# A change to a kernel

A Trainium2 kernel in raw Bass. Each change is traced through the code before it is run; then its result is given, and at the end why.

## The inputs

From the reference program:

~~~python
kernel_name = 'mk_seq_preln_d1_jaxref_r8_5503c7'
~~~

The reference program's inputs, by name, type and shape:

~~~text
L0_attn_x: float32 [8, 512, 256]
L0_attn_Wq: float32 [256, 256]
L0_attn_Wk: float32 [256, 256]
L0_attn_Wv: float32 [256, 256]
L0_attn_Wo: float32 [256, 256]
L0_attn_lambda_q1: float32 [8]
L0_attn_lambda_k1: float32 [8]
L0_attn_lambda_q2: float32 [8]
L0_attn_lambda_k2: float32 [8]
L0_attn_gamma: float32 [16]
L0_ffn_w1: float32 [682, 256]
L0_ffn_w3: float32 [682, 256]
L0_ffn_w2: float32 [256, 682]
~~~

## The kernel

This version passes the check below. Parts that the changes do not touch are left out, as marked.

~~~python
from contextlib import ExitStack
import numpy as np
import concourse.bass as bass
from concourse import mybir
F32, BF16, F16 = mybir.dt.float32, mybir.dt.bfloat16, mybir.dt.float16
ALU = mybir.AluOpType
ACT = mybir.ActivationFunctionType
AX = mybir.AxisListType
B, T, E = 8, 512, 256
H, HD = 16, 8
VD = 2 * HD
P = 128
NT = T // P
EC = E // P
HIDDEN = int(2 * E * 4 / 3)
HB = 114
NB = -(-HIDDEN // HB)
HPAD = HB * NB
QUADS = 2 * H // 4
SLOTS = 8
ROWS = 32
BLOCK = ROWS // (HD // 2)
SHIFT_ROW = 6
LAMBDA_INIT = 0.8 - 0.6 * float(np.exp(-0.3 * 12))
EPS = 1e-5
ROOT_VD = float(VD) ** 0.5
SQUARE_MAX = 2.0 ** 62 * (1 - 2.0 ** -20)
MEAN_MAX = 2.0 ** 124 * (1 - 2.0 ** -18)
SCALE = HD ** -0.5
HALF_SUM = 2.0 ** 15
ROW_SUM = 2.0 ** 9
SHIFT_UNIT = 2.0 ** 14
FLOOR = 1e-30
PASSES = ((0, 0), (0, 1), (1, 0))
Q_BLOCKS = ((0, 1, 2), (2, 1, 1))
K_BLOCKS = ((0, 2, 2), (1, 1, 1))
PV_SLOTS = (0, 2, 4, 6)
TILES = 16 * QUADS
JOBS = {}
def _place(t, *job):
    JOBS.setdefault(t, []).append(job)
X1T_LAG = 1
AT_LAG = 2
X1T_AT = (7, 8)
QK_AT = (9, 11, 13, 15)
AT_AT = (18, 19)
OP_AT = (21, 23)
X2T_AT = (31, 33)
A_AT = (35, 39, 43, 47, 53, 59)
B_AT = (37, 41, 45, 51, 55, 61)
DN_AT = (3, 4, 5, 6)
V_AT = (29, 62)
LN1_AT = (1, 3, 4)
LN2_AT = (23, 27, 28)
ROPE_AT = {13: (0, 6), 18: (6, 11), 20: (11, 14), 24: (14, 16)}
CAST_AT = {18: (0, 1), 24: (2, 3)}
for _c in range(EC):
    _place(X1T_AT[_c], "pre", "X1T", _c)
for _j, _t in enumerate(QK_AT):
    _place(_t, "pre", "QK", _j)
for _h in range(2):
    _place(V_AT[_h], "pre", "V", _h)
for _k in range(QUADS):
    _place(8 * _k + 1, "att", "OT", _k)
    _place(8 * _k + 2, "att", "MT", _k)
for _n in range(2):
    _place(AT_AT[_n], "post", "AT", _n)
    _place(OP_AT[_n], "post", "OP", _n)
    _place(X2T_AT[_n], "post", "X2T", _n)
for _m in range(NB):
    _place(A_AT[_m], "post", "A", _m)
    _place(B_AT[_m], "post", "B", _m)
for _n in range(NT):
    _place(DN_AT[_n], "down", "DN", _n)
LAST_JOBS = {}
for _t, _jobs in JOBS.items():
    for _cat, _name, _n in _jobs:
        _t2 = {"A": 35 + 2 * _n, "B": 37 + 2 * _n, "DN": 14 + _n}.get(_name, _t)
        LAST_JOBS.setdefault(_t2, []).append((_cat, _name, _n))
def jobs_at(t, i):
    return (LAST_JOBS if i == B else JOBS).get(t, ())
ORDER = [job for t in sorted(JOBS) for job in JOBS[t]]
HELD = {"S": 1.0, "ST": 0.9, "OT": 1.5, "MT": 1.4, "X1T": 1.6, "QK": 1.4, "V": 1.4, "AT": 2.5, "OP": 1.5, "X2T": 2.5, "A": 2.5,
        "B": 1.5, "DN": 1.5}
POOL_OF = {}
SHARED = (0, 1, 2, 3, 4, 5, 6)
def _banks():
    free = [0.0] * 7
    for _ in range(4):
        bank = {}
        for t in range(8 * QUADS):
            k, m = t // 8, t % 8
            items = ([("S", 16 * ((k + 2) % QUADS) + 2 * m + j) for j in range(2)] + [("ST", 16 * k + 2 * m + j) for j in range(2)]
                     + [job[1:] for job in JOBS.get(t, ())])
            for name, n in items:
                x = min(POOL_OF.get(name, SHARED), key=lambda x: free[x])
                bank[name, n] = x
                free[x] = t + HELD[name] + (0.4 * (n % 2) if name in ("S", "ST") else 0)
        free = [f - 8 * QUADS for f in free]
    return bank
BANK = _banks()
PRE_USED = {("X1T", c): c for c in range(EC)} | {("QK", j): 2 + j for j in range(4)} | {("V", h): 6 + h for h in range(2)}
POST_USED = ({("AT", n): n for n in range(2)} | {("OP", n): 2 + n for n in range(2)} | {("X2T", n): 4 + n for n in range(2)}
             | {("A", m): 6 + 2 * m for m in range(NB)} | {("B", m): 7 + 2 * m for m in range(NB)})
NPRE, NPOST = len(PRE_USED), len(POST_USED)
def job_batch(cat, name, k, i):
    if cat == "pre":
        return i + 1, k
    if cat == "post":
        return i - 1, k
    if cat == "down":
        return i - 2, k
    if name == "OT":
        return (i, k - 2) if k >= 2 else (i - 1, k + 6)
    return (i, k + 1) if k < 7 else (i + 1, 0)
def wait(eng, sem, value):
    if value > 0:
        eng.wait_ge(sem, value)
def build(nc, x, wqk, wv, wo, w1, w3, w2, rope, ident_in, pads, lam_in, gamma_in, out):
    with ExitStack() as ctx:
        def sb(name, shape, dt):
            return ctx.enter_context(nc.sbuf_tensor(name, shape, dt))
        def pb(name, shape, dt):
            return ctx.enter_context(nc.psum_tensor(name, shape, dt))
        def sem(name):
            return ctx.enter_context(nc.semaphore(name))
        scratch = [nc.dram_tensor(f"stack_{s}", [2 * H, ROWS, T], F16).ap() for s in "qk"]
        ident = sb("ident", [P, P], F32)
        identh = sb("identh", [P, P], F16)
        ones = sb("ones", [P, P], F32)
# ... lines 131 to 135 left out
        unscale = sb("unscale", [P, 4], F32)
        upscale = sb("upscale", [P, 4], F32)
        qk_l1 = sb("qk_l1", [P, 2], F32)
# ... lines 139 to 148 left out
        abs_sums = sb("abs_sums", [P, 5], F32)
        scales = sb("scales", [P, 3], F32)
# ... lines 151 to 153 left out
        out_scale = sb("out_scale", [P, 1], F32)
# ... lines 155 to 159 left out
        x_res = sb("x_res", [P, NT, E], F32)
# ... lines 161 to 163 left out
        raw = sb("raw", [P, 4, T], F32)
# ... lines 165 to 178 left out
        o_in = sb("o_in", [P, 8], F32)
        o_rms = sb("o_rms", [P, 8], F32)
        o_rms_in = sb("o_rms_in", [P, 8], F32)
        attn = sb("attn", [P, NT, E], F32)
        attnT = sb("attnT", [P, EC, T], F32)
        attn_parts = attnT[:, :, :].rearrange("p c t -> p (c t)").bitcast(F16).rearrange("p (a c t) -> p a c t", a=2, c=EC)
        x2 = sb("x2", [P, NT, E], F32)
        x2n = attnT[:, :, :].rearrange("p c (n e) -> p (c n) e", e=E)
        stats = [sb(f"stats{n}", [P, NT, 6], F32) for n in (1, 2)]
        mean_var = [sb(f"mean_var{n}", [P, NT, 2], F32) for n in (1, 2)]
        var_eps = [sb(f"var_eps{n}", [P, NT], F32) for n in (1, 2)]
        neg_mean = [sb(f"neg_mean{n}", [P, NT], F32) for n in (1, 2)]
        rstd = [sb(f"rstd{n}", [P, NT], F32) for n in (1, 2)]
# ... lines 192 to 203 left out
        banks = [pb(f"bank{n}", [P, T], F32) for n in range(7)]
        o_bank = pb("o_bank", [P, T], F32)
        ld_x = sem("ld_x")
        ld_xres = sem("ld_xres")
        ld_w = {n: sem(f"ld_{n}") for n in ("ident", "qk", "rope", "vo", "tern", "small", "pads")}
        scr_written = sem("scr_written")
        stack_loaded = [sem(f"stack_loaded{q}") for q in range(QUADS)]
        shift_loaded = [sem(f"shift_loaded{n}") for n in range(2)]
        out_stored = sem("out_stored")
        consts = sem("consts")
        abs_done = sem("abs_done")
        scale_ready = sem("scale_ready")
        setup = sem("setup")
        lam_sum = sem("lam_sum")
        lam_exp = sem("lam_exp")
# ... lines 219 to 222 left out
        qk_unit = sem("qk_unit")
        qk_split = sem("qk_split")
        wo_scaled = sem("wo_scaled")
        vo_unit = sem("vo_unit")
# ... lines 227 to 233 left out
        pre_ready, mt_ready, ot_ready, post_ready, down_ready = (
            sem(n) for n in ("pre_ready", "mt_ready", "ot_ready", "post_ready", "down_ready"))
        pre_used, mt_used, ot_used, post_used, down_used = (
            sem(n) for n in ("pre_used", "mt_used", "ot_used", "post_used", "down_used"))
# ... lines 238 to 259 left out
        QK_READY = 2
        OUT_STEPS = 10
        CASTS, ROPE = 4, 16
        def rope_count(b, n):
            return ROPE * (b - 1) + 2 + n
# ... lines 265 to 278 left out
        def max_slot(m, j):
            return 2 * (1 - m % 2) + j
# ... lines 281 to 290 left out
        def bank_number(name, n, b):
            if b == B - 1 and name == "X2T":
                return n
            if b == B - 1 and name in ("A", "B"):
                return 2 + (2 * n + "AB".index(name)) % 5
            return BANK[name, n]
        def job_bank(name, n, b):
            return banks[bank_number(name, n, b)]
        x_v = x.rearrange("b (n p) e -> b p n e", p=P)
        out_v = out.rearrange("b (n p) e -> b p n e", p=P)
        block = ctx.enter_context(nc.Block())
        @block.sync
        def _(sp):
            def load_x(b, dst, done):
                sp.dma_start(dst[:, :, :], x_v[b]).then_inc(done, 16)
            def write_part(side, part):
                rows = scratch[side].rearrange("h (f c a) t -> (h f) c (a t)", c=BLOCK // 2, a=2)
                first, step, count = (Q_BLOCKS, K_BLOCKS)[side][part]
                src = parts[:, side, part].rearrange("p a t -> p (a t)")
                sp.dma_start(rows[:, first:first + step * (count - 1) + 1:step],
                             src.unsqueeze(1).to_broadcast([P, count, 2 * T])).then_inc(scr_written, 16)
            def write_parts(side, b):
                if side == 0:
                    for q in range(QUADS):
                        wait(sp, stack_loaded[q], 32 * b)
                sp.wait_ge(rope_step, rope_count(b, 8 if side == 0 else 16))
                for part in range(2):
                    write_part(side, part)
            def load_stack(b, q):
                if q == 0:
                    sp.wait_ge(scr_written, 64 * b + 64)
                if q == QUADS - 1:
                    wait(sp, st_ready, 128 * b)
                for side, dst in enumerate((q_stack, k_stack)):
                    src = scratch[side].rearrange("(g s) r t -> g (s r) t", s=4)
                    sp.dma_start(dst[:, q, :], src[q]).then_inc(stack_loaded[q], 16)
            def load_shift(b, q):
                sp.wait_ge(mt_used, 8 * b + q + 1)
                for slot in range(4):
                    row = ROWS * slot + SHIFT_ROW
                    sp.dma_start(q_stack[row:row + 2, q, :],
                                 max_rows[2 * slot:2 * slot + 2, q % 2, :]).then_inc(shift_loaded[q % 2], 16)
            def iteration(i, att, pre, post, down):
                if pre and not post:
                    sp.wait_ge(ln_out[0], 4)
                if pre:
                    load_x(i + 1, x_pre, ld_x)
                if att and post:
                    load_stack(i, 7)
                if post:
                    wait(sp, post_used, NPOST * (i - 1))
                    load_x(i - 1, x_res, ld_xres)
                for k in range(QUADS):
                    if down and k == 1:
                        sp.wait_ge(down_used, NT * (i - 1))
                        sp.dma_start(out_v[i - 2], x2[:, :, :]).then_inc(out_stored, 16)
                    if att and k < 7:
                        load_shift(i, k + 1)
                    if pre:
                        if k == 2:
                            write_parts(0, i + 1)
                        if k == 3:
                            write_parts(1, i + 1)
                        if k == 4:
                            for q in range(4):
                                load_stack(i + 1, q)
                        if k == 5:
                            load_stack(i + 1, 4)
                        if k == 6:
                            load_stack(i + 1, 5)
                        if k == 7:
                            load_shift(i + 1, 0)
                if pre:
                    load_stack(i + 1, 6)
            load_x(0, x_pre, ld_x)
            sp.dma_start(ident[:, :], ident_in).then_inc(ld_w["ident"], 16)
            sp.dma_start(wqk_raw, wqk.rearrange("(c p) j m -> p c j m", p=P)).then_inc(ld_w["qk"], 16)
            sp.dma_start(cos_sin[:, :, :], rope.rearrange("a p t -> p a t")).then_inc(ld_w["rope"], 16)
            sp.dma_start(lam_v[:, :, :], lam_in.partition_broadcast(P)).then_inc(ld_w["small"], 16)
            sp.dma_start(gcol[:, :], gamma_in).then_inc(ld_w["small"], 16)
            for w, src in enumerate((w1, w3)):
                sp.dma_start(w13_raw[:, w], src.rearrange("(c p) h -> p c h", p=P)).then_inc(ld_w["tern"], 16)
            sp.dma_start(w2_raw, w2.rearrange("(m p) e -> p m e", p=HB)).then_inc(ld_w["tern"], 16)
            sp.dma_start(wv_raw, wv.rearrange("(c p) e -> p c e", p=P)).then_inc(ld_w["vo"], 16)
            sp.dma_start(wo_raw, wo.rearrange("(c p) e -> p c e", p=P)).then_inc(ld_w["vo"], 16)
            for side in range(2):
# ... lines 377 to 379 left out
            for done, value, side, part in ((cast_done, 2, 0, 0), (cast_done, 4, 1, 0), (rope_step, 2, 0, 1),
                                            (first_rope, 14, 1, 1)):
                sp.wait_ge(done, value)
                write_part(side, part)
            sp.wait_ge(ld_w["pads"], 32)
            for q in range(QUADS):
                load_stack(0, q)
            load_shift(0, 0)
            iteration(0, True, True, False, False)
            iteration(1, True, True, True, False)
            for i in range(2, B - 1):
                iteration(i, True, True, True, True)
            iteration(B - 1, True, False, True, True)
            iteration(B, False, False, True, True)
            iteration(B + 1, False, False, False, True)
            sp.wait_ge(out_stored, 16 * B)
        @block.tensor
        def _(pe):
            last_on_bank = {}
            def take_bank(name, n, b):
                x = bank_number(name, job_slot.get((name, n), n), b)
                if x in last_on_bank:
                    used, value = released(*last_on_bank[x])
                    wait(pe, used, value)
                last_on_bank[x] = (name, n, b)
                return banks[x]
# ... lines 406 to 436 left out
            def transpose_tiles(d, src, idn):
                for n in range(NT):
                    t = pe.transpose(d[:, n * P:n * P + P], src(n), idn)
                return t
# ... lines 441 to 501 left out
            def iteration(i, att, pre, post, down):
                for t in range(8 * QUADS):
                    k, m = t // 8, t % 8
                    if k + 2 < QUADS and att:
                        scores(i, k + 2, m)
                    if k + 2 >= QUADS and pre:
                        scores(i + 1, k + 2 - QUADS, m)
                    if att:
                        transposed_scores(i, k, m)
                    if m in PV_SLOTS and (att if k else post):
                        values(*((i, k - 1) if k else (i - 1, QUADS - 1)), PV_SLOTS.index(m))
                    for cat, name, n in jobs_at(t, i):
                        if runs(cat, name, n, att, pre, post, down):
                            b, q = job_batch(cat, name, n, i)
                            dense(name, q, b)
            pe.wait_ge(ld_w["ident"], 16)
            pe.wait_ge(consts, 6)
            for c in range(EC):
                dense("X1T", c, 0)
            pe.wait_ge(qk_abs, 1)
            for c in range(EC):
                mm = pe.matmul(banks[2][:, :], ones[:, :], raw[:, c, :], start=(c == 0), stop=(c == EC - 1))
            mm.then_inc(qk_sum_ready, 1)
            for j in range(4):
                pe.wait_ge(qk_split, 2 if j < 2 else 4)
                dense("QK", j, 0)
            pe.wait_ge(abs_done, 6)
            pe.matmul(banks[3][:, 0:5], ones[:, :], abs_sums[:, 0:5], start=True, stop=True).then_inc(scale_ready, 1)
            pe.wait_ge(vo_split, 2)
            for h in range(2):
                dense("V", h, 0)
            pe.wait_ge(setup, 1)
            for m in range(SLOTS):
                scores(0, 0, m)
# ... lines 536 to 556 left out
            def copy_x1T(b, c):
                act.wait_ge(pre_ready, NPRE * b + PRE_USED["X1T", c] + 1)
                act.copy(xhT[:, 0, c, :], banks[BANK["X1T", c]][:, :]).then_inc(xh_high, 1)
            def copy_raw(b, j):
                act.wait_ge(pre_ready, NPRE * b + PRE_USED["QK", j] + 1)
                if b > 0:
                    act.wait_ge(rope_step, rope_count(b, 0))
                act.copy(raw[:, j, :], banks[BANK["QK", j]][:, :]).then_inc(pre_used, 1)
            def copy_v(b, h):
                act.wait_ge(pre_ready, NPRE * b + PRE_USED["V", h] + 1)
                wait(act, pv_done, 32 * (b - 1))
                act.activation(v_sb[:, b % 2, 2 * h:2 * h + 2, :, 0:VD],
                               banks[BANK["V", h]][:, :].rearrange("p (n h e) -> p n h e", n=2, h=H), ACT.Copy,
                               scale=unscale[:, 0:1]).then_inc(pre_used, 1)
            def copy_o(b, q):
                act.wait_ge(pv_done, 32 * b + 4 * q + 4)
                wait(act, ot_ready, 8 * b + q)
                act.copy(o_sb[:, :], o_bank[:, :]).then_inc(o_copied, 1)
# ... lines 575 to 592 left out
            def copy_attnT(b, c):
                act.wait_ge(post_ready, NPOST * b + POST_USED["AT", c] + 1)
                act.copy(attn_parts[:, 0, c, :], banks[BANK["AT", c]][:, :]).then_inc(attn_high, 1)
            def x2_high(b, c):
                act.wait_ge(post_ready, NPOST * b + POST_USED["X2T", c] + 1)
                act.copy(x2T[:, 0, c, :], job_bank("X2T", c, b)[:, :]).then_inc(x2h_done, 1)
            def tanh(b, m):
                act.wait_ge(post_ready, NPOST * b + POST_USED["A", m] + 1)
                if m >= 2:
                    act.wait_ge(post_used, NPOST * b + POST_USED["A", m - 2] + 1)
                act.activation(th[:, m % 2, :], job_bank("A", m, b)[0:HB, :], ACT.Tanh,
                               scale=half[0:HB, 0:1]).then_inc(tanh_done, 1)
            def g_high(b, m):
                act.wait_ge(post_used, NPOST * b + POST_USED["B", m] + 1)
                act.copy(gT[:, 0, m, :], g[:, m % 2, :]).then_inc(ghi_done, 1)
            def iteration(i, att, pre, post, down):
                for t in range(8 * QUADS):
                    k, m = t // 8, t % 8
                    if m == 3 and (att if k < 7 else pre):
                        copy_max_rows(*job_batch("att", "MT", k, i))
                    if m == 7 and (att if k else post):
                        copy_o(*((i, k - 1) if k else (i - 1, QUADS - 1)))
                    for cat, name, n in jobs_at(t - 1, i):
                        if not runs(cat, name, n, att, pre, post, down):
                            continue
                        if name == "X1T":
                            copy_x1T(i + 1, n)
                        elif name == "QK":
                            copy_raw(i + 1, n)
                        elif name == "V":
                            copy_v(i + 1, n)
                        elif name == "AT":
                            copy_attnT(i - 1, n)
                        elif name == "X2T":
                            x2_high(i - 1, n)
                        elif name == "A":
                            tanh(i - 1, n)
                    if att:
                        if t == SLOTS and i == 0:
                            act.wait_ge(ternary, 3)
                            act.wait_ge(vo_split, 4)
                        exps(i, k, m)
                    if pre:
                        for n in CAST_AT.get(t, ()):
                            cast_part(i + 1, n)
                    for cat, name, n in jobs_at(t - 1, i):
                        if name == "B" and post:
                            g_high(i - 1, n)
# ... lines 641 to 665 left out
        def _(dve):
            def row_maxima(b, q, m):
                for j in range(2):
                    dve.wait_ge(s_ready, 128 * b + 16 * q + 2 * m + j + 1)
                    dve.tensor_reduce(row_max[:, q % 2, m // 2, max_slot(m, j):max_slot(m, j) + 1], banks[BANK["S", 16 * q + 2 * m + j]][:, :], AX.X,
                                      ALU.max).then_inc(s_used, 1)
            def split_max_high(b, q):
                dve.wait_ge(s_used, 128 * b + 16 * q + 16)
                wait(dve, mt_ready, 8 * b + q)
                dve.tensor_scalar(max_parts[:, :, :, 0], row_max[:, q % 2], -1.0 / SHIFT_UNIT, None,
                                  ALU.mult).then_inc(max_hi, 1)
            def split_max_low(b, q):
                dve.wait_ge(max_hi, 8 * b + q + 1)
                dve.scalar_tensor_tensor(out=max_parts[:, :, :, 1], in0=row_max[:, q % 2], scalar=-1.0 / SHIFT_UNIT,
                                         in1=max_parts[:, :, :, 0], op0=ALU.mult,
                                         op1=ALU.subtract).then_inc(max_split, 1)
            def o_view(q):
                return banks[BANK["OT", (q + 2) % 8]][:, :].rearrange("p (n s e) -> p n s e", n=NT, s=4)
            def out_recip(b, q):
                dve.wait_ge(ot_ready, 8 * b + q + 1)
                wait(dve, ot_used, 8 * b + q)
                dve.reciprocal(o_recip[:, :, :], o_view(q)[:, :, :, VD]).then_inc(o_recip_done, 1)
            def out_scale_heads(b, q):
                dve.wait_ge(o_recip_done, 8 * b + q + 1)
                wait(dve, o_step, OUT_STEPS * (8 * b + q - 2) + 2)
                dve.tensor_tensor(o_scaled[:, q % 2], o_view(q)[:, :, :, 0:VD],
                                  o_recip[:, :, :].unsqueeze(3).to_broadcast([P, NT, 4, VD]), ALU.mult).then_inc(ot_used, 1)
            def ln_stats(s, src, b, tiles=range(NT)):
                for n in tiles:
                    dve.bn_stats(stats[s][:, n, :], src[:, n, :]).then_inc(ln_step[s], 1)
            def ln_stats_written(s, b):
                wait(dve, ln_out[s], 4 * b)
                dve.wait_ge(ln_step[s], 8 * b + 4)
            def ln_aggregate(s, b):
                for n in range(NT):
                    dve.bn_aggr(mean_var[s][:, n, :], stats[s][:, n, :]).then_inc(ln_step[s], 1)
            def xh_low(b, c):
                dve.wait_ge(xh_high, 2 * b + c + 1)
                dve.tensor_tensor(xhT[:, 1, c, :], banks[BANK["X1T", c]][:, :], xhT[:, 0, c, :],
                                  ALU.subtract).then_inc(pre_used, 1)
            def attn_low(b, c):
                dve.wait_ge(attn_high, 2 * b + c + 1)
                dve.tensor_tensor(attn_parts[:, 1, c, :], banks[BANK["AT", c]][:, :], attn_parts[:, 0, c, :],
                                  ALU.subtract).then_inc(post_used, 1)
            def residual(b, h):
                dve.wait_ge(post_ready, NPOST * b + POST_USED["OP", h] + 1)
                if h == 0:
                    dve.wait_ge(ld_xres, 16 * b + 16)
                    wait(dve, out_stored, 16 * b)
                dve.scalar_tensor_tensor(out=x2[:, 2 * h:2 * h + 2, :],
                                         in0=banks[BANK["OP", h]][:, :].rearrange("p (n e) -> p n e", n=2),
                                         scalar=unscale[:, 1:2], in1=x_res[:, 2 * h:2 * h + 2, :], op0=ALU.mult,
                                         op1=ALU.add).then_inc(post_used, 1)
            def x2_low(b, c):
                dve.wait_ge(x2h_done, 2 * b + c + 1)
                dve.tensor_tensor(x2T[:, 1, c, :], job_bank("X2T", c, b)[:, :], x2T[:, 0, c, :],
                                  ALU.subtract).then_inc(post_used, 1)
            def gate_a(b, m):
                dve.wait_ge(post_used, NPOST * b + POST_USED["A", m])
                dve.wait_ge(tanh_done, NB * b + m + 1)
                dve.scalar_tensor_tensor(out=gate[:, :], in0=th[:, m % 2, :], scalar=1.0,
                                         in1=job_bank("A", m, b)[0:HB, :], op0=ALU.add,
                                         op1=ALU.mult).then_inc(post_used, 1)
            def gate_b(b, m):
                dve.wait_ge(post_used, NPOST * b + POST_USED["A", m] + 1)
                dve.wait_ge(post_ready, NPOST * b + POST_USED["B", m] + 1)
                wait(dve, glo_done, NB * b + max(m - 1, 0))
                dve.scalar_tensor_tensor(out=g[:, m % 2, :], in0=gate[:, :], scalar=0.125,
                                         in1=job_bank("B", m, b)[0:HB, :], op0=ALU.mult,
                                         op1=ALU.mult).then_inc(post_used, 1)
            def finish(b, n):
                dve.wait_ge(down_ready, NT * b + n + 1)
                dve.scalar_tensor_tensor(out=x2[:, n, :], in0=banks[BANK["DN", n]][:, 0:E], scalar=out_scale[:, 0:1],
                                         in1=x2[:, n, :], op0=ALU.mult, op1=ALU.add).then_inc(down_used, 1)
            def iteration(i, att, pre, post, down):
                for t in range(8 * QUADS):
                    k, m = t // 8, t % 8
                    if att if k < 7 else pre:
                        b, q = job_batch("att", "MT", k, i)
                        if m == 0:
                            split_max_high(b, q)
                        if m == 1:
                            split_max_low(b, q)
                    if m == 2 and (att if k >= 2 else post):
                        out_recip(*job_batch("att", "OT", k, i))
                        out_scale_heads(*job_batch("att", "OT", k, i))
                    if pre:
                        if t == LN1_AT[0]:
                            dve.wait_ge(ld_x, 16 * (i + 1) + 16)
                        if LN1_AT[0] <= t < LN1_AT[0] + 2:
                            ln_stats(0, x_pre, i + 1, [2 * (t - LN1_AT[0]), 2 * (t - LN1_AT[0]) + 1])
                        if t == LN1_AT[1]:
                            ln_aggregate(0, i + 1)
                        for cat, name, n in jobs_at(t - X1T_LAG, i):
                            if name == "X1T":
                                xh_low(i + 1, n)
                    if post:
                        for cat, name, n in jobs_at(t - AT_LAG, i):
                            if name == "AT":
                                attn_low(i - 1, n)
                        for h in range(2):
                            if t == OP_AT[h] + 1:
                                residual(i - 1, h)
                            if t == OP_AT[h] + 2:
                                dve.wait_ge(post_used, NPOST * (i - 1) + POST_USED["OP", h] + 1)
                                ln_stats(1, x2, i - 1, [2 * h, 2 * h + 1])
                        if t == LN2_AT[1]:
                            ln_aggregate(1, i - 1)
                        for cat, name, n in jobs_at(t - 2, i):
                            if name == "X2T":
                                x2_low(i - 1, n)
                            if name == "A":
                                gate_a(i - 1, n)
                        for cat, name, n in jobs_at(t - 1, i):
                            if name == "B":
                                gate_b(i - 1, n)
                    if down:
                        for cat, name, n in jobs_at(t - 1, i):
                            if name == "DN":
                                finish(i - 2, n)
                    if t == LN1_AT[1] - 1 and pre:
                        ln_stats_written(0, i + 1)
                    if t == LN2_AT[1] - 1 and post:
                        ln_stats_written(1, i - 1)
                    if k + 2 < QUADS and att:
                        row_maxima(i, k + 2, m)
                    if k + 2 >= QUADS and pre:
                        row_maxima(i + 1, k + 2 - QUADS, m)
            dve.memset(ones[:, :], 1.0).then_inc(consts, 1)
            dve.memset(minus_half[:, :], -0.5).then_inc(consts, 1)
            dve.memset(eps[:, :], EPS).then_inc(consts, 1)
            dve.memset(v_sb[:, :, :, :, VD:VD + 1], ROOT_VD).then_inc(consts, 1)
            dve.memset(o_bank[:, :], 0.0).then_inc(consts, 1)
            dve.memset(abs_sums[:, 0:5], 0.0).then_inc(abs_done, 1)
            dve.wait_ge(ld_w["ident"], 16)
            dve.tensor_copy(identh[:, :], ident[:, :]).then_inc(consts, 1)
# ... lines 802 to 808 left out
            dve.wait_ge(lam_sum, 2)
            dve.tensor_reduce(lam_s[:, :], lam_p[:, :, :], AX.X, ALU.add).then_inc(lam_sum, 1)
            def split_high(rawv, high, n, done):
                dve.tensor_scalar(high, rawv, upscale[:, n:n + 1], None, ALU.mult).then_inc(done, 1)
            def split_low(rawv, high, low, n, done):
                dve.scalar_tensor_tensor(out=low, in0=rawv, scalar=upscale[:, n:n + 1], in1=high, op0=ALU.mult,
                                         op1=ALU.subtract).then_inc(done, 1)
            for c in range(EC):
                xh_low(0, c)
            dve.wait_ge(ld_w["qk"], 16)
            dve.wait_ge(qk_sum_ready, 1)
            dve.tensor_reduce(qk_l1[:, :], banks[2][:, :].rearrange("p (s n) -> p s n", s=2), AX.X, ALU.max).then_inc(qk_unit, 1)
            dve.wait_ge(qk_unit, 1)
            dve.tensor_scalar(unscale[:, 2:4], qk_l1[:, :], 1.0 / ROW_SUM, FLOOR, ALU.mult, ALU.max).then_inc(qk_unit, 1)
            dve.wait_ge(qk_unit, 2)
            dve.reciprocal(upscale[:, 2:4], unscale[:, 2:4]).then_inc(qk_unit, 1)
            dve.scalar_tensor_tensor(out=exp_scale[:, :], in0=unscale[:, 2:3], scalar=SCALE, in1=unscale[:, 3:4],
                                     op0=ALU.mult, op1=ALU.mult).then_inc(exp_scaled, 1)
            dve.wait_ge(qk_unit, 3)
            for side in range(2):
                rawv, high, low = (v[:, :, 2 * side:2 * side + 2, :] for v in (wqk_raw, wqk_parts[:, 0], wqk_parts[:, 1]))
# ... lines 830 to 844 left out
                dve.tensor_reduce(abs_sums[:, w:w + 1], w13_raw[:, w].rearrange("p c h -> p (c h)"), AX.X, ALU.add,
                                  apply_absolute_value=True).then_inc(abs_done, 1)
            dve.tensor_reduce(abs_sums[0:HB, 2:3], w2_raw.rearrange("p m e -> p (m e)"), AX.X, ALU.add,
                              apply_absolute_value=True).then_inc(abs_done, 1)
            dve.wait_ge(ld_w["rope"], 16)
            cos, sin = cos_sin[:, 0, :], cos_sin[:, 1, :]
            for side, room in enumerate((x2, x_res)):
                even, odd, rot = raw[:, 2 * side, :], raw[:, 2 * side + 1, :], roped_even[:, side, :]
                odd_sin, even_sin = (room[:, 2 * n:2 * n + 2, :].rearrange("p n e -> p (n e)") for n in range(2))
                dve.wait_ge(pre_used, PRE_USED["QK", 2 * side] + 1)
                dve.tensor_tensor(rot, even, cos, ALU.mult).then_inc(first_rope, 1)
                dve.tensor_tensor(even_sin, even, sin, ALU.mult).then_inc(first_rope, 1)
                dve.wait_ge(pre_used, PRE_USED["QK", 2 * side + 1] + 1)
                dve.tensor_tensor(odd_sin, odd, sin, ALU.mult).then_inc(first_rope, 1)
                dve.wait_ge(first_rope, 6 * side + 3)
                dve.tensor_tensor(odd, odd, cos, ALU.mult).then_inc(first_rope, 1)
                dve.tensor_tensor(rot, rot, odd_sin, ALU.subtract).then_inc(first_rope, 1)
                dve.wait_ge(first_rope, 6 * side + 4)
                dve.tensor_tensor(odd, even_sin, odd, ALU.add).then_inc(first_rope, 1)
            for a in range(2):
                v = roped_even[:, 1, :] if a == 0 else raw[:, 3, :]
                dve.wait_ge(cast_done, 2 + a + 1)
                dve.tensor_tensor(parts[:, 1, 1, a, :], v, parts[:, 1, 0, a, :], ALU.subtract).then_inc(first_rope, 1)
            dve.wait_ge(scale_ready, 1)
            dve.tensor_scalar(unscale[:, 0:2], banks[3][:, 3:5], 1.0 / HALF_SUM, FLOOR, ALU.mult, ALU.max).then_inc(vo_unit, 1)
            dve.wait_ge(vo_unit, 1)
            dve.reciprocal(upscale[:, 0:2], unscale[:, 0:2]).then_inc(vo_unit, 1)
            dve.wait_ge(vo_unit, 2)
            split_high(wv_raw, wv_parts[:, 0], 0, vo_split)
            dve.wait_ge(vo_split, 1)
            split_low(wv_raw, wv_parts[:, 0], wv_parts[:, 1], 0, vo_split)
            dve.wait_ge(lam_exp, 1)
            dve.tensor_scalar(neg_lam[:, :], lam_e[:, 1:2], -LAMBDA_INIT, None, ALU.add).then_inc(lam_done, 1)
            dve.wait_ge(lam_done, 1)
            dve.tensor_tensor(neg_lam[:, :], neg_lam[:, :], lam_e[:, 0:1], ALU.subtract).then_inc(lam_done, 1)
            dve.tensor_scalar(scales[:, :], banks[3][:, 0:3], 1.0 / (HIDDEN * E), None, ALU.mult).then_inc(setup, 1)
            dve.wait_ge(setup, 1)
            dve.tensor_scalar(half[:, :], scales[:, :], 0.5, None, ALU.mult).then_inc(setup, 1)
            dve.tensor_scalar(neg_half[:, :], scales[:, :], -0.5, None, ALU.mult).then_inc(setup, 1)
            dve.tensor_tensor(s13[:, :], scales[:, 0:1], scales[:, 1:2], ALU.mult).then_inc(setup, 1)
            dve.wait_ge(setup, 4)
            dve.scalar_tensor_tensor(out=out_scale[:, :], in0=s13[:, :], scalar=4.0, in1=scales[:, 2:3],
                                     op0=ALU.mult, op1=ALU.mult).then_inc(setup, 1)
            for w, (rawv, dst) in enumerate(((w13_raw[:, 0].rearrange("p c h -> p (c h)"), t13[:, 0].rearrange("p c h -> p (c h)")),
                                             (w13_raw[:, 1].rearrange("p c h -> p (c h)"), t13[:, 1].rearrange("p c h -> p (c h)")),
                                             (w2_raw.rearrange("p m e -> p (m e)"), t2[:, :, :].rearrange("p m e -> p (m e)")))):
                rows, n = rawv.shape
                wait(dve, ternary, w)
                dve.tensor_scalar(below[0:rows, 0:n], rawv, neg_half[0:rows, w:w + 1], None, ALU.is_lt).then_inc(setup, 1)
                dve.wait_ge(setup, 6 + w)
                dve.scalar_tensor_tensor(out=dst, in0=rawv, scalar=half[0:rows, w:w + 1], in1=below[0:rows, 0:n],
                                         op0=ALU.is_gt, op1=ALU.subtract).then_inc(ternary, 1)
# ... lines 897 to 913 left out
        def _(pool):
            def rope_ops(b, first, last):
                for n in range(first, last):
                    pool.wait_ge(rope_step, rope_count(b, n))
                    rotate_and_split(b, n)
# ... lines 919 to 939 left out
            def wait_apart(sem, value):
                pool.wait_ge(sem, value)
                pool.sem_inc(seen, 1)
            def layer_norm(s, src, dst, b):
                pool.wait_ge(ln_step[s], 8 * b + 8)
                pool.tensor_tensor(var_eps[s][:, :], mean_var[s][:, :, 1], eps[:, 0:NT], ALU.add).then_inc(ln_center[s], 1)
                pool.tensor_scalar(neg_mean[s][:, :], mean_var[s][:, :, 0], -1.0, None, ALU.mult).then_inc(ln_center[s], 1)
                pool.wait_ge(ln_center[s], 2 * b + 2)
                pool.tensor_tensor(rstd[s][:, :], var_eps[s][:, :], minus_half[:, 0:NT], ALU.pow).then_inc(ln_rstd[s], 1)
                if s == 0:
                    wait(pool, pre_ready, NPRE * (b - 1) + 2)
                    wait(pool, glo_done, NB * (b - 2))
                wait_apart(ln_rstd[s], b + 1)
                for n in range(NT):
                    pool.tensor_scalar(dst[:, n, :], src[:, n, :], neg_mean[s][:, n:n + 1], rstd[s][:, n:n + 1],
                                       ALU.add, ALU.mult).then_inc(ln_out[s], 1)
            def out_normalise(b, q):
                step = OUT_STEPS * (8 * b + q)
                heads = o_scaled[:, q % 2].rearrange("p n (a j) e -> p n a j e", j=2)
                squares = o_sq[:, :, :, :].rearrange("p n a e -> p (n a) e")
                if q == 0 and b == 0:
                    pool.wait_ge(lam_done, 2)
                wait_apart(ot_used, 8 * b + q + 1)
                pool.tensor_scalar(o_mul[:, :, :, :], heads[:, :, :, 1], neg_lam[:, 0:1], None, ALU.mult).then_inc(o_step, 1)
                pool.wait_ge(o_step, step + 1)
                pool.tensor_tensor(o_diff[:, :, :, :], heads[:, :, :, 0], o_mul[:, :, :, :], ALU.add).then_inc(o_step, 1)
                wait_apart(o_step, step + 2)
                pool.tensor_scalar(o_sq[:, :, :, :], o_diff[:, :, :, :], SQUARE_MAX, -SQUARE_MAX, ALU.min,
                                   ALU.max).then_inc(o_step, 1)
                pool.wait_ge(o_step, step + 3)
                pool.tensor_tensor(o_sq[:, :, :, :], o_sq[:, :, :, :], o_sq[:, :, :, :], ALU.mult).then_inc(o_step, 1)
                pool.wait_ge(o_step, step + 4)
                pool.tensor_tensor(o_sum[:, :, :], squares[:, :, 0:8], squares[:, :, 8:16], ALU.add).then_inc(o_step, 1)
                pool.wait_ge(o_step, step + 5)
                pool.tensor_tensor(o_sum[:, :, 0:4], o_sum[:, :, 0:4], o_sum[:, :, 4:8], ALU.add).then_inc(o_step, 1)
                pool.wait_ge(o_step, step + 6)
                pool.tensor_tensor(o_sum[:, :, 0:2], o_sum[:, :, 0:2], o_sum[:, :, 2:4], ALU.add).then_inc(o_step, 1)
                pool.wait_ge(o_step, step + 7)
                pool.tensor_tensor(o_sum[:, :, 0], o_sum[:, :, 0], o_sum[:, :, 1], ALU.add).then_inc(o_step, 1)
                pool.wait_ge(o_step, step + 8)
                pool.tensor_tensor(o_ms[:, :], o_sum[:, :, 0], eps[:, :], ALU.add).then_inc(o_step, 1)
                pool.wait_ge(o_step, step + 9)
                pool.tensor_tensor(o_rms[:, :], o_ms[:, :], minus_half[:, :], ALU.pow).then_inc(o_step, 1)
                pool.tensor_scalar(o_in[:, :], o_ms[:, :], MEAN_MAX, ROOT_VD, ALU.is_lt, ALU.mult).then_inc(o_masked, 1)
                pool.wait_ge(o_step, step + 10)
                pool.wait_ge(o_masked, 8 * b + q + 1)
                pool.tensor_tensor(o_rms_in[:, :], o_rms[:, :], o_in[:, :], ALU.mult).then_inc(o_rms_done, 1)
                if q == 0:
                    wait(pool, post_ready, NPOST * (b - 1) + POST_USED["AT", 1] + 1)
                pool.wait_ge(o_rms_done, 8 * b + q + 1)
                pool.tensor_tensor(attn[:, :, q * 2 * VD:(q + 1) * 2 * VD].rearrange("p n (a e) -> p n a e", a=2),
                                   o_diff[:, :, :, :],
                                   o_rms_in[:, :].rearrange("p (n a) -> p n a", a=2).unsqueeze(3).to_broadcast([P, NT, 2, VD]),
                                   ALU.mult).then_inc(o_norm, 1)
            def g_low(b, m):
                pool.wait_ge(ghi_done, NB * b + m + 1)
                pool.tensor_tensor(gT[:, 1, m, :], g[:, m % 2, :], gT[:, 0, m, :], ALU.subtract).then_inc(glo_done, 1)
            def iteration(i, att, pre, post, down):
                for t in range(8 * QUADS):
                    k = t // 8
                    if t % 8 == 5 and (att if k >= 2 else post):
                        out_normalise(*job_batch("att", "OT", k, i))
                    if pre and t == LN1_AT[2]:
                        layer_norm(0, x_pre, x1n, i + 1)
                    if pre and t in ROPE_AT:
                        rope_ops(i + 1, *ROPE_AT[t])
                    if post and t == LN2_AT[2]:
                        layer_norm(1, x2, x2n, i - 1)
                    for cat, name, n in jobs_at(t - 2, i):
                        if name == "B" and post:
                            g_low(i - 1, n)
            pool.wait_ge(consts, 6)
            layer_norm(0, x_pre, x1n, 0)
            for a in range(2):
# ... lines 1014 to 1023 left out
def rope_tables():
    angle = (1.0 / np.float32(1250) ** np.linspace(0.0, 1.0, HD // 2, dtype=np.float32)).astype(np.float32)
    freqs = np.arange(T, dtype=np.float32)[:, None] * angle
    rows = np.tile(freqs.T, (2 * H, 1)).astype(np.float32)
    return np.stack([np.cos(rows), np.sin(rows)]).astype(np.float32)
def kernel(**inputs):
# ... lines 1030 to 1032 left out
    def rotary_pairs(w):
        return w.reshape(2 * H, HD // 2, 2, E).transpose(3, 2, 0, 1).reshape(E, 2, P)
    def pad_hidden(w):
        return np.concatenate([w, np.zeros((HPAD - HIDDEN,) + w.shape[1:], w.dtype)])
# ... lines 1037 to 1039 left out
    arrays = {
# ... lines 1041 to 1046 left out
        "gamma": np.tile(a["L0_attn_gamma"], P // VD).reshape(P, 1),
# ... lines 1048 to 1050 left out
    args = [nc.dram_tensor(k, v.shape, mybir.dt.from_np(v.dtype), kind="ExternalInput").ap() for k, v in arrays.items()]
    out = nc.dram_tensor("out", (B, T, E), F32, kind="ExternalOutput").ap()
# ... lines 1053 to 1056 left out
~~~

## The check

Each version is built for the chip and then run in the instruction-level simulator with its race detector on. The run must end, and the outputs must be finite and agree with the reference within bounds. A version can fail by a data race, a semaphore race, a deadlock, NaN or inf, wrong values, a read of memory that it has not written, or a refusal by the build. The simulator fills memory that was never written with NaN and refuses most reads of bytes that still belong to an earlier tile.

## Change 1, to the kernel above

~~~diff
--- before.py
+++ after.py
@@ -39,30 +39,30 @@
 JOBS = {}
 def _place(t, *job):
     JOBS.setdefault(t, []).append(job)
-X1T_LAG = 1
+X1T_LAG = 2
 AT_LAG = 2
-X1T_AT = (7, 8)
-QK_AT = (9, 11, 13, 15)
-AT_AT = (18, 19)
+X1T_AT = (6, 8)
+QK_AT = (11, 13, 15, 19)
+AT_AT = (17, 18)
 OP_AT = (21, 23)
-X2T_AT = (31, 33)
-A_AT = (35, 39, 43, 47, 53, 59)
-B_AT = (37, 41, 45, 51, 55, 61)
-DN_AT = (3, 4, 5, 6)
-V_AT = (29, 62)
-LN1_AT = (1, 3, 4)
-LN2_AT = (23, 27, 28)
-ROPE_AT = {13: (0, 6), 18: (6, 11), 20: (11, 14), 24: (14, 16)}
-CAST_AT = {18: (0, 1), 24: (2, 3)}
+X2T_AT = (30, 32)
+A_AT = (35, 39, 45, 49, 53, 59)
+B_AT = (37, 43, 47, 51, 55, 61)
+DN_AT = (3, 5, 7, 27)
+V_AT = (29, 31)
+LN1_AT = (0, 2, 3)
+LN2_AT = (24, 27, 27)
+ROPE_AT = {14: (0, 6), 20: (6, 11), 27: (11, 14), 33: (14, 16)}
+CAST_AT = {21: (0, 1), 33: (2, 3)}
+for _k in range(QUADS):
+    _place(8 * _k + 1, "att", "OT", _k)
+    _place(8 * _k + 2, "att", "MT", _k)
 for _c in range(EC):
     _place(X1T_AT[_c], "pre", "X1T", _c)
 for _j, _t in enumerate(QK_AT):
     _place(_t, "pre", "QK", _j)
 for _h in range(2):
     _place(V_AT[_h], "pre", "V", _h)
-for _k in range(QUADS):
-    _place(8 * _k + 1, "att", "OT", _k)
-    _place(8 * _k + 2, "att", "MT", _k)
 for _n in range(2):
     _place(AT_AT[_n], "post", "AT", _n)
     _place(OP_AT[_n], "post", "OP", _n)
@@ -73,17 +73,15 @@
 for _n in range(NT):
     _place(DN_AT[_n], "down", "DN", _n)
 LAST_JOBS = {}
-for _t, _jobs in JOBS.items():
+for _t, _jobs in sorted(JOBS.items()):
     for _cat, _name, _n in _jobs:
         _t2 = {"A": 35 + 2 * _n, "B": 37 + 2 * _n, "DN": 14 + _n}.get(_name, _t)
         LAST_JOBS.setdefault(_t2, []).append((_cat, _name, _n))
 def jobs_at(t, i):
     return (LAST_JOBS if i == B else JOBS).get(t, ())
 ORDER = [job for t in sorted(JOBS) for job in JOBS[t]]
-HELD = {"S": 1.0, "ST": 0.9, "OT": 1.5, "MT": 1.4, "X1T": 1.6, "QK": 1.4, "V": 1.4, "AT": 2.5, "OP": 1.5, "X2T": 2.5, "A": 2.5,
-        "B": 1.5, "DN": 1.5}
-POOL_OF = {}
-SHARED = (0, 1, 2, 3, 4, 5, 6)
+HELD = {"S": 1.0, "ST": 0.9, "OT": 1.5, "MT": 1.4, "X1T": 2.5, "QK": 1.4, "V": 1.4, "AT": 2.5, "OP": 2.5, "X2T": 2.5, "A": 2.5,
+        "B": 1.5, "DN": 2.5}
 def _banks():
     free = [0.0] * 7
     for _ in range(4):
@@ -93,7 +91,7 @@
             items = ([("S", 16 * ((k + 2) % QUADS) + 2 * m + j) for j in range(2)] + [("ST", 16 * k + 2 * m + j) for j in range(2)]
                      + [job[1:] for job in JOBS.get(t, ())])
             for name, n in items:
-                x = min(POOL_OF.get(name, SHARED), key=lambda x: free[x])
+                x = min(range(7), key=lambda x: free[x])
                 bank[name, n] = x
                 free[x] = t + HELD[name] + (0.4 * (n % 2) if name in ("S", "ST") else 0)
         free = [f - 8 * QUADS for f in free]
@@ -182,7 +180,7 @@
         attn = sb("attn", [P, NT, E], F32)
         attnT = sb("attnT", [P, EC, T], F32)
         attn_parts = attnT[:, :, :].rearrange("p c t -> p (c t)").bitcast(F16).rearrange("p (a c t) -> p a c t", a=2, c=EC)
-        x2 = sb("x2", [P, NT, E], F32)
+        x2 = sb("x2", [P, 2, NT, E], F32)
         x2n = attnT[:, :, :].rearrange("p c (n e) -> p (c n) e", e=E)
         stats = [sb(f"stats{n}", [P, NT, 6], F32) for n in (1, 2)]
         mean_var = [sb(f"mean_var{n}", [P, NT, 2], F32) for n in (1, 2)]
@@ -209,7 +207,7 @@
         scr_written = sem("scr_written")
         stack_loaded = [sem(f"stack_loaded{q}") for q in range(QUADS)]
         shift_loaded = [sem(f"shift_loaded{n}") for n in range(2)]
-        out_stored = sem("out_stored")
+        out_stored = [sem(f"out_stored{n}") for n in range(2)]
         consts = sem("consts")
         abs_done = sem("abs_done")
         scale_ready = sem("scale_ready")
@@ -341,17 +339,16 @@
                     wait(sp, post_used, NPOST * (i - 1))
                     load_x(i - 1, x_res, ld_xres)
                 for k in range(QUADS):
-                    if down and k == 1:
+                    if down and k == 4:
                         sp.wait_ge(down_used, NT * (i - 1))
-                        sp.dma_start(out_v[i - 2], x2[:, :, :]).then_inc(out_stored, 16)
+                        sp.dma_start(out_v[i - 2], x2[:, i % 2, :, :]).then_inc(out_stored[i % 2], 16)
                     if att and k < 7:
                         load_shift(i, k + 1)
                     if pre:
-                        if k == 2:
+                        if k == 3:
                             write_parts(0, i + 1)
-                        if k == 3:
+                        if k == 4:
                             write_parts(1, i + 1)
-                        if k == 4:
                             for q in range(4):
                                 load_stack(i + 1, q)
                         if k == 5:
@@ -392,7 +389,8 @@
             iteration(B - 1, True, False, True, True)
             iteration(B, False, False, True, True)
             iteration(B + 1, False, False, False, True)
-            sp.wait_ge(out_stored, 16 * B)
+            for n in range(2):
+                sp.wait_ge(out_stored[n], 16 * (B // 2))
         @block.tensor
         def _(pe):
             last_on_bank = {}
@@ -520,13 +518,13 @@
                 dense("X1T", c, 0)
             pe.wait_ge(qk_abs, 1)
             for c in range(EC):
-                mm = pe.matmul(banks[2][:, :], ones[:, :], raw[:, c, :], start=(c == 0), stop=(c == EC - 1))
+                mm = pe.matmul(o_bank[:, :], ones[:, :], raw[:, c, :], start=(c == 0), stop=(c == EC - 1))
             mm.then_inc(qk_sum_ready, 1)
             for j in range(4):
                 pe.wait_ge(qk_split, 2 if j < 2 else 4)
                 dense("QK", j, 0)
             pe.wait_ge(abs_done, 6)
-            pe.matmul(banks[3][:, 0:5], ones[:, :], abs_sums[:, 0:5], start=True, stop=True).then_inc(scale_ready, 1)
+            pe.matmul(o_bank[:, 0:5], ones[:, :], abs_sums[:, 0:5], start=True, stop=True).then_inc(scale_ready, 1)
             pe.wait_ge(vo_split, 2)
             for h in range(2):
                 dense("V", h, 0)
@@ -711,8 +709,8 @@
                 dve.wait_ge(post_ready, NPOST * b + POST_USED["OP", h] + 1)
                 if h == 0:
                     dve.wait_ge(ld_xres, 16 * b + 16)
-                    wait(dve, out_stored, 16 * b)
-                dve.scalar_tensor_tensor(out=x2[:, 2 * h:2 * h + 2, :],
+                    wait(dve, out_stored[b % 2], 16 * (b // 2))
+                dve.scalar_tensor_tensor(out=x2[:, b % 2, 2 * h:2 * h + 2, :],
                                          in0=banks[BANK["OP", h]][:, :].rearrange("p (n e) -> p n e", n=2),
                                          scalar=unscale[:, 1:2], in1=x_res[:, 2 * h:2 * h + 2, :], op0=ALU.mult,
                                          op1=ALU.add).then_inc(post_used, 1)
@@ -735,8 +733,8 @@
                                          op1=ALU.mult).then_inc(post_used, 1)
             def finish(b, n):
                 dve.wait_ge(down_ready, NT * b + n + 1)
-                dve.scalar_tensor_tensor(out=x2[:, n, :], in0=banks[BANK["DN", n]][:, 0:E], scalar=out_scale[:, 0:1],
-                                         in1=x2[:, n, :], op0=ALU.mult, op1=ALU.add).then_inc(down_used, 1)
+                dve.scalar_tensor_tensor(out=x2[:, b % 2, n, :], in0=banks[BANK["DN", n]][:, 0:E], scalar=out_scale[:, 0:1],
+                                         in1=x2[:, b % 2, n, :], op0=ALU.mult, op1=ALU.add).then_inc(down_used, 1)
             def iteration(i, att, pre, post, down):
                 for t in range(8 * QUADS):
                     k, m = t // 8, t % 8
@@ -764,11 +762,11 @@
                             if name == "AT":
                                 attn_low(i - 1, n)
                         for h in range(2):
-                            if t == OP_AT[h] + 1:
+                            if t == OP_AT[h] + 2:
                                 residual(i - 1, h)
-                            if t == OP_AT[h] + 2:
+                            if t == OP_AT[h] + 3:
                                 dve.wait_ge(post_used, NPOST * (i - 1) + POST_USED["OP", h] + 1)
-                                ln_stats(1, x2, i - 1, [2 * h, 2 * h + 1])
+                                ln_stats(1, x2[:, (i - 1) % 2], i - 1, [2 * h, 2 * h + 1])
                         if t == LN2_AT[1]:
                             ln_aggregate(1, i - 1)
                         for cat, name, n in jobs_at(t - 2, i):
@@ -780,7 +778,7 @@
                             if name == "B":
                                 gate_b(i - 1, n)
                     if down:
-                        for cat, name, n in jobs_at(t - 1, i):
+                        for cat, name, n in jobs_at(t - 2, i):
                             if name == "DN":
                                 finish(i - 2, n)
                     if t == LN1_AT[1] - 1 and pre:
@@ -817,7 +815,7 @@
                 xh_low(0, c)
             dve.wait_ge(ld_w["qk"], 16)
             dve.wait_ge(qk_sum_ready, 1)
-            dve.tensor_reduce(qk_l1[:, :], banks[2][:, :].rearrange("p (s n) -> p s n", s=2), AX.X, ALU.max).then_inc(qk_unit, 1)
+            dve.tensor_reduce(qk_l1[:, :], o_bank[:, :].rearrange("p (s n) -> p s n", s=2), AX.X, ALU.max).then_inc(qk_unit, 1)
             dve.wait_ge(qk_unit, 1)
             dve.tensor_scalar(unscale[:, 2:4], qk_l1[:, :], 1.0 / ROW_SUM, FLOOR, ALU.mult, ALU.max).then_inc(qk_unit, 1)
             dve.wait_ge(qk_unit, 2)
@@ -848,7 +846,7 @@
                               apply_absolute_value=True).then_inc(abs_done, 1)
             dve.wait_ge(ld_w["rope"], 16)
             cos, sin = cos_sin[:, 0, :], cos_sin[:, 1, :]
-            for side, room in enumerate((x2, x_res)):
+            for side, room in enumerate((x2[:, 0], x_res)):
                 even, odd, rot = raw[:, 2 * side, :], raw[:, 2 * side + 1, :], roped_even[:, side, :]
                 odd_sin, even_sin = (room[:, 2 * n:2 * n + 2, :].rearrange("p n e -> p (n e)") for n in range(2))
                 dve.wait_ge(pre_used, PRE_USED["QK", 2 * side] + 1)
@@ -866,7 +864,7 @@
                 dve.wait_ge(cast_done, 2 + a + 1)
                 dve.tensor_tensor(parts[:, 1, 1, a, :], v, parts[:, 1, 0, a, :], ALU.subtract).then_inc(first_rope, 1)
             dve.wait_ge(scale_ready, 1)
-            dve.tensor_scalar(unscale[:, 0:2], banks[3][:, 3:5], 1.0 / HALF_SUM, FLOOR, ALU.mult, ALU.max).then_inc(vo_unit, 1)
+            dve.tensor_scalar(unscale[:, 0:2], o_bank[:, 3:5], 1.0 / HALF_SUM, FLOOR, ALU.mult, ALU.max).then_inc(vo_unit, 1)
             dve.wait_ge(vo_unit, 1)
             dve.reciprocal(upscale[:, 0:2], unscale[:, 0:2]).then_inc(vo_unit, 1)
             dve.wait_ge(vo_unit, 2)
@@ -877,7 +875,7 @@
             dve.tensor_scalar(neg_lam[:, :], lam_e[:, 1:2], -LAMBDA_INIT, None, ALU.add).then_inc(lam_done, 1)
             dve.wait_ge(lam_done, 1)
             dve.tensor_tensor(neg_lam[:, :], neg_lam[:, :], lam_e[:, 0:1], ALU.subtract).then_inc(lam_done, 1)
-            dve.tensor_scalar(scales[:, :], banks[3][:, 0:3], 1.0 / (HIDDEN * E), None, ALU.mult).then_inc(setup, 1)
+            dve.tensor_scalar(scales[:, :], o_bank[:, 0:3], 1.0 / (HIDDEN * E), None, ALU.mult).then_inc(setup, 1)
             dve.wait_ge(setup, 1)
             dve.tensor_scalar(half[:, :], scales[:, :], 0.5, None, ALU.mult).then_inc(setup, 1)
             dve.tensor_scalar(neg_half[:, :], scales[:, :], -0.5, None, ALU.mult).then_inc(setup, 1)
@@ -997,14 +995,14 @@
             def iteration(i, att, pre, post, down):
                 for t in range(8 * QUADS):
                     k = t // 8
-                    if t % 8 == 5 and (att if k >= 2 else post):
-                        out_normalise(*job_batch("att", "OT", k, i))
                     if pre and t == LN1_AT[2]:
                         layer_norm(0, x_pre, x1n, i + 1)
+                    if post and t == LN2_AT[2]:
+                        layer_norm(1, x2[:, (i - 1) % 2], x2n, i - 1)
                     if pre and t in ROPE_AT:
                         rope_ops(i + 1, *ROPE_AT[t])
-                    if post and t == LN2_AT[2]:
-                        layer_norm(1, x2, x2n, i - 1)
+                    if t % 8 == 3 and (att if k >= 2 else post):
+                        out_normalise(*job_batch("att", "OT", k, i))
                     for cat, name, n in jobs_at(t - 2, i):
                         if name == "B" and post:
                             g_low(i - 1, n)
~~~

### Trace

1. Hunks in order.
 - Constants: `X1T_LAG` 2. X1T, QK, AT, X2T, A, B, DN, V, LN1, LN2, ROPE and CAST steps move. OT/MT are placed first in `JOBS`.
 - `LAST_JOBS` iterates sorted steps.
 - `HELD`: X1T, OP, DN rise to 2.5; `POOL_OF`/`SHARED` go, giving `range(7)`.
 - `x2` becomes [P, 2, NT, E]; `out_stored` becomes two semaphores.
 - SP: store at k == 4; `write_parts(0)` at k == 3, `write_parts(1)` at k == 4; two final waits.
 - PE and DVE setup: sums move from banks[2]/banks[3] to `o_bank`.
 - DVE: residual at OP+2, stats at OP+3, finish at DN+2, all with a slot index.
 - Pool: both layer norms precede rope, and `out_normalise` moves to t % 8 == 3.

2. Partly left out: dense, released, scores, values, transposed_scores, cast_part, rotate_and_split, copy_max_rows, runs, exps. Their inner waits are not guessed at.

3. `o_bank` in setup: does the zero memset race with the sums? It increments `consts`, and PE does `pe.wait_ge(consts, 6)` first. The six increments shown are five memsets and `identh`. `qk_l1` is reduced after `qk_sum_ready`. PE's second sum follows `qk_split` 4, which DVE produces after `qk_unit` 3, hence after that reduction. DVE reads columns 3:5 after `scale_ready`, then 0:3 with `setup` 1, and PE waits `setup` 1 before `scores(0, 0, m)`, so later values matmuls cannot overtake these reads.

4. Does leftover data in `o_bank` matter where a zero used to be? Leftovers are finite sums. `o_view` reads only columns 0:VD and VD of each 32, i.e. 17; the other rows go through the transpose but are not consumed. The Trainium skill's PSUM page says a first matmul of a group overwrites and clears bits per bank and quadrant. A group that accumulated on old contents would already be wrong for the second group, since only setup writes zero. Closed as far as the printed lines reach.

5. `x2` slots. Batch b is written by `residual` in iteration b+1, finished in b+2, stored in b+2 from slot `i % 2`, equal to `(i-2) % 2`.
 - b = 0 and 1 wait for 0.
 - b = 2 waits `out_stored[0]` 16, from iteration 2's store; residual(2) runs in iteration 3.
 - b = 7 waits `out_stored[1]` 48: batches 1, 3, 5.
 - Final waits are 64 each, four stores each.
 Each semaphore has one DMA at a time, since the next store of a parity depends on that residual wait. The rope scratch `x2[:, 0]` is DVE's own, before residual(0).

6. Store wait: `down_used` NT*(i-1) at i = 2 is 4, met by finish at t = 5, 7, 9, 29. SP reaches it at k == 4. Could it starve PE? load_shift(i, 4) is issued at k == 3 and serves t = 32; load_shift(i, 5) is issued after t = 29 and its MT at t = 34, and is needed at t = 40. `write_parts(1)` waits for rope 16 (Pool t = 33, ACT cast t = 33). load_shift(i, 6) and load_stack(i+1, 0) follow, both needed at t = 48. No cycle.

7. load_stack(i+1, 0..3) overwrites stacks: load_shift(i, 5) ahead of it waits `mt_used` 8i+6, behind MT at t = 34, after transposed scores q = 3 (t ≤ 31). The TensorE page says matmuls complete in order. Covered.

8. gT: DN3 now reads it at t = 27 of iteration i. `g_high(i-1, 0)` waits `post_used` of B0, whose matmul is at t = 37, later on PE. In iteration B, DN runs at 14..17 and B at 37. Ordered.

9. Increment order. DVE gives `post_used`: AT 19, 20; OP 23, 25; X2T 32, 34; A/B 37, 38, 41, 44, 47, 48, 51, 52, 55, 56, 61, 62. This matches POST_USED. `pre_used` has two writers: xh_low at t = 8, 10 on DVE, ACT's QK copies at 12, 14, 16, 20, then V at 30, 32. A QK matmul reads the low half of xhT, so its copy follows both xh_low increments, provided dense waits for that half (unseen). In LAST_JOBS t = 37 holds B0 (key 37) then A1 (key 39); t = 39 holds B1 (43) then A2 (45); t = 47 holds B5. `post_ready` order stays B then A.

10. Bank reuse against consumer position, the likely deadlock.
 - t = 7: DN1 free 7.5 and X1T0 8.5 are held, five items take the other five.
 - t = 8: the five lowest are 7.5, 7.9, 8.0, 8.3, 8.4; X1T0 stays.
 - t = 9: X1T0 (8.5) may be reused; DVE releases it at t = 8 before that step's maxima. DN2 and X1T1 stay.
 - t = 18: six items end on OT's 18.5; DVE's `out_scale_heads` at t = 18 precedes row_maxima(18) and needs only `o_step` of head group q-2.
 - t = 19: AT0 19.5 and AT1 20.5 stay; MT's 19.4 may go, and ACT copies it at t = 19 before exps(19).
 - t = 49: six items, with B2 at 48.5 released by gate_b at 48.
 - t = 51: five items, A3 at 51.5 and one 51.4 stay.
 No release requires a later PE item.

11. Last post iteration: DVE takes DN0, DN1, DN2, AT0, DN3, AT1 at 16, 17, 18, 19, 19, 20; PE issues AT0 before DN3 at t = 17 (sorted keys 17, 27). Same order, so any shared bank unwinds.

12. Layer norms. LN1: stats t = 0, 1; `ln_stats_written` t = 1 after them; aggregate t = 2; Pool t = 3. LN2: stats 24, 26; written check at 26 comes later in the loop body than the stats; aggregate 27; Pool 27; X2T at 30. The slice `x2[:, (i-1) % 2]` is [P, NT, E], as `src[:, n, :]` expects. Pool's earlier `out_normalise` waits `ot_used` from DVE 8k+2, and for q == 0 at t = 19 it waits AT1's `post_ready`, PE t = 18. AT itself needs group 7, normalised at t = 11.

13. Rope: raw tiles arrive at ACT 12, 14, 16, 20; ops 0-5 at 14, 6-10 at 20, 11-13 at 27, 14-15 at 33; casts at 21 and 33. Pool waiting at 20 for ACT's 21 needs nothing from Pool's later steps, as DVE's `o_step` need is two groups old. V copies at 30, 32 wait `pv_done` 32*i, complete by t = 6.

14. Space: `x2` adds 4096 bytes per partition; the total cannot be formed from the printed allocations. Operands keep engines: Pool still reads SBUF only, and DVE's `o_bank` reads take one PSUM input.

15. Forecast: no fault is found. The riskiest new access is the sums in `o_bank`, closed by `pe.wait_ge(consts, 6)` and `pe.wait_ge(setup, 1)`; next the late finish into `x2`, closed by `wait(dve, out_stored[b % 2], 16 * (b // 2))`. Residual doubt lies in the unseen rope scratch and SBUF total. A pass is expected.

Verdict before the run: it passes the check (chance of passing: 83 in 100).

### Result

The version passed the check. It also gave the right result on a Trainium2 chip.

## Why change 1 passed

A near version failed with a data race:

~~~text
PsumBankConflict: PSUM bank conflict (core 0): PE WRITE(bank3) and the earlier Activation READ(bank3) both use PSUM bank 3, partitions 0-31, and nothing orders them: the earlier instruction is Activation instruction #8 and engine PE is only synchronized with Activation instructions through #6.
Prior Instruction I-9061 : ACT TensorCopy wait:S[pre_ready]>=6 out=[dt.float32@raw_set+1536:[[2048, 128], [1, 512]]] in=[dt.float32@bank3_set:[[512, 128], [1, 512]]]  update:S[pre_used]++1
[cut]
~~~

From that version to this one (the hunks that bear on the fault; 6 others are left out):

~~~diff
--- before.py
+++ after.py
@@ -524,5 +525,5 @@
                 dense("QK", j, 0)
             pe.wait_ge(abs_done, 6)
-            pe.matmul(banks[3][:, 0:5], ones[:, :], abs_sums[:, 0:5], start=True, stop=True).then_inc(scale_ready, 1)
+            pe.matmul(o_bank[:, 0:5], ones[:, :], abs_sums[:, 0:5], start=True, stop=True).then_inc(scale_ready, 1)
             pe.wait_ge(vo_split, 2)
             for h in range(2):
@@ -864,5 +865,5 @@
                 dve.tensor_tensor(parts[:, 1, 1, a, :], v, parts[:, 1, 0, a, :], ALU.subtract).then_inc(first_rope, 1)
             dve.wait_ge(scale_ready, 1)
-            dve.tensor_scalar(unscale[:, 0:2], banks[3][:, 3:5], 1.0 / HALF_SUM, FLOOR, ALU.mult, ALU.max).then_inc(vo_unit, 1)
+            dve.tensor_scalar(unscale[:, 0:2], o_bank[:, 3:5], 1.0 / HALF_SUM, FLOOR, ALU.mult, ALU.max).then_inc(vo_unit, 1)
             dve.wait_ge(vo_unit, 1)
             dve.reciprocal(upscale[:, 0:2], unscale[:, 0:2]).then_inc(vo_unit, 1)
@@ -875,5 +876,5 @@
             dve.wait_ge(lam_done, 1)
             dve.tensor_tensor(neg_lam[:, :], neg_lam[:, :], lam_e[:, 0:1], ALU.subtract).then_inc(lam_done, 1)
-            dve.tensor_scalar(scales[:, :], banks[3][:, 0:3], 1.0 / (HIDDEN * E), None, ALU.mult).then_inc(setup, 1)
+            dve.tensor_scalar(scales[:, :], o_bank[:, 0:3], 1.0 / (HIDDEN * E), None, ALU.mult).then_inc(setup, 1)
             dve.wait_ge(setup, 1)
             dve.tensor_scalar(half[:, :], scales[:, :], 0.5, None, ALU.mult).then_inc(setup, 1)
~~~

The setup sums are the easy place to break. Both are bare matmuls that skip `take_bank`, so its wait for the last reader of the bank they write is missing. The near version kept the second sum in `banks[3]`. Its message names the pair: PE's write to bank3 and the ACT copy I-9061. That copy waits `pre_ready>=6`, which is `PRE_USED["QK", 3] + 1`, and writes at 1536 = 3·512, so it is `copy_raw(0, 3)`. QK 3 therefore sat in bank 3. The wait printed right before the sum is for `abs_done` 6, and by the message it does not order this copy: PE is synchronized with Activation only through #6, and the copy is #8.

This version writes `o_bank`, which the `BANK` table never hands out. Its earlier users are ordered:
- the memset, by `pe.wait_ge(consts, 6)`;
- the `qk_l1` read, ahead of `qk_split` (the splits are partly left out);
- the two later reads, by `scale_ready`, and then `pe.wait_ge(setup, 1)` before any attention work.

The rule comes from the message. The Trainium skill's PSUM page agrees: two engines must not touch one bank and quadrant at once. The passing kernel also summed in `banks[3]`. Its protection was likely its old bank table or an earlier `take_bank` wait; that table is not recomputed here.

The trace in hindsight. The forecast was right. Step 3 decided it, by ordering every `o_bank` access in setup, and step 15 named those sums as the riskiest access. The trace did not say why the move was needed: in the near version, by its message, QK 3 sat in bank 3, where the second sum was written. Step 10 spot-checked the steady loop only, not the setup's bare matmuls. Steps 3, 4, 9 and 13 rest partly on left-out lines (the QK splits, values, dense, rotate_and_split). The result settles the SBUF total, in the build, and the leftovers in `o_bank` and the rope scratch, in the simulator, for this version; the chip's right result is a separate run.

To carry over. When a retimed schedule recomputes a bank table, check every access that names a bank by a fixed number and bypasses the allocator's wait, setup matmuls first, against the tile the new table puts there.
